# A change to a kernel

A Trainium2 kernel in raw Bass. Each change is traced through the code before it is run; then its result is given, and at the end why.

## The inputs

From the reference program:

~~~python
kernel_name = 'mk_adj_preln_d2_adj_r2_67c38e'
_drawn_inputs = setup_inputs
def setup_inputs(seed: int=0):
    np.random.seed(seed)
    _w = jnp.asarray
    def _rec_inputs():
        import jax
        import jax.numpy as jnp
        _gk = jax.random.key(seed)
        x = -0.006082 + 1.001 * jax.random.normal(jax.random.fold_in(_gk, 1), (8192, 64), jnp.float32)
        _w = (1.0 + jnp.arange(8192, dtype=jnp.float32)) ** (-0.5)
        _w = _w / _w.mean()
        _pij = jnp.clip(0.000244141 * _w[:, None] * _w[None, :], 0.0, 1.0)
        _a = jax.random.uniform(jax.random.fold_in(_gk, 2), (8192, 8192)) < _pij
        adj = _a.astype(jnp.int32)
        return (x, adj)
    x, adj = _rec_inputs()
    def _L0_gnn_setup():
        import jax, jax.numpy as jnp
        import numpy as np
        ALPHA = 0.2
        NEG_INF = -9000000000000000.0
        key = jax.random.key(seed)
        k1, k2, k3, k4 = jax.random.split(key, 4)
        N, F_IN, F_OUT = (512, 64, 64)
        h = jax.random.normal(k1, (N, F_IN), dtype=jnp.float32)
        adj = jax.random.randint(k2, (N, N), 0, 2, dtype=jnp.int32)
        lim_W = 1.414 * np.sqrt(6.0 / (F_IN + F_OUT))
        W = jax.random.uniform(k3, (F_IN, F_OUT), minval=-lim_W, maxval=lim_W, dtype=jnp.float32)
        lim_a = 1.414 * np.sqrt(6.0 / (2 * F_OUT + 1))
        a = jax.random.uniform(k4, (2 * F_OUT, 1), minval=-lim_a, maxval=lim_a, dtype=jnp.float32)
        return {'h': h, 'adj': adj, 'W': W, 'a': a}
    _L0_gnn_all = _L0_gnn_setup()
    _L0_gnn_in = {k: v for k, v in _L0_gnn_all.items() if k in ('W', 'a')}
    del _L0_gnn_all
    def _L1_gnn_setup():
        import jax, jax.numpy as jnp
        import numpy as np
        ALPHA = 0.2
        MASK_VAL = -9000000000000000.0
        key = jax.random.key(seed)
        k1, k2, k3 = jax.random.split(key, 3)
        N, D = (4096, 64)
        h = jax.random.normal(k1, (N, D), dtype=jnp.float32)
        adj = jax.random.randint(k2, (N, N), 0, 2, dtype=jnp.int32)
        a = jax.random.normal(k3, (2 * D, 1), dtype=jnp.float32) * (1.414 / np.sqrt(D))
        return {'h': h, 'adj': adj, 'a': a}
    _L1_gnn_all = _L1_gnn_setup()
    _L1_gnn_in = {k: v for k, v in _L1_gnn_all.items() if k in ('a',)}
    del _L1_gnn_all
    return {'x': x, 'adj': adj, 'L0_gnn_W': _L0_gnn_in['W'], 'L0_gnn_a': _L0_gnn_in['a'], 'L1_gnn_a': _L1_gnn_in['a']}
def setup_inputs(seed=0):
    import zlib
    import numpy as np
    out = dict(_drawn_inputs(seed))
    spreads = {}
    factors = {}
    for name, (base, spread) in spreads.items():
        noise = np.random.default_rng([zlib.crc32(name.encode()), seed]).standard_normal(out[name].shape)
        drawn = base * np.exp(spread * noise) if base else spread * noise
        out[name] = jnp.asarray(drawn.astype(out[name].dtype))
    for name, factor in factors.items():
        out[name] = (out[name] * factor).astype(out[name].dtype)
    return out
~~~

## The kernel

This version passes the check below. Parts that the changes do not touch are left out, as marked.

~~~python
import concourse.bass as bass
from concourse import mybir
from contextlib import ExitStack
F32 = mybir.dt.float32
F16 = mybir.dt.float16
I32 = mybir.dt.int32
U32 = mybir.dt.uint32
I16 = mybir.dt.int16
ALU = mybir.AluOpType
ACT = mybir.ActivationFunctionType
AX = mybir.AxisListType
P = 128
# ... lines 13 to 21 left out
RING = 4
# ... lines 23 to 33 left out
def chunks_of(t):
    return sum(c for _, c in units_of(t))
def groups_of(t):
    return -(-chunks_of(t) // 4)
# ... lines 38 to 52 left out
class Tile:
    def __init__(self, t, i=0):
        def so_far(of, tiles=None, per_turn=RING):
            return sum(of(k) for k in (range(t) if tiles is None else tiles)) + i * (per_turn * of(t))
        self.static, self.t = t, i * RING + t
        self.par, self.ring = t % 2, t % RING
        self.pair = i * (RING // 2) + t // 2
        self.units, self.chunks, self.groups = units_of(t), chunks_of(t), groups_of(t)
        self.segments, self.levels = segments_of(t), levels_of(t)
        self.slots = 8 * sum(r for r, _ in self.units)
        self.chunk = so_far(chunks_of)
        self.unit = so_far(lambda k: len(units_of(k)))
        self.segment = so_far(lambda k: len(segments_of(k)))
        self.group = so_far(groups_of)
        self.group_static = sum(groups_of(k) for k in range(t))
        self.ring_chunks = so_far(chunks_of, range(t % RING, t, RING), 1)
        self.take_step = so_far(take_steps)
        self.score_step = so_far(score_steps)
    def groups_until(self, back):
        return self.group - sum(groups_of(k) for k in range(self.static - back + 1, self.static))
# ... lines 73 to 75 left out
    def back(self, k):
        return Tile(self.s - k, self.i) if 0 <= self.s - k < self.tiles else None
def each_step(eng, tiles, lag, step, start=0):
    first = -(-(HEAD + lag) // RING) * RING
    for s in range(start, first):
        step(Window(s, 0, tiles))
    with eng.Fori(0, (tiles - first) // RING) as i:
        for s in range(first, first + RING):
            step(Window(s, i, tiles))
    for s in range(tiles, tiles + lag):
        step(Window(s, 0, tiles))
def gat_kernel(nc, x_d, adj_d, w_d, a0_d, a1_d, out_d):
    N, D = x_d.shape
    NT = N // P
    WORDS = N // BITS
    HALF = N // 2
    TAIL = NT - HEAD
# ... lines 93 to 99 stand in the diff
    BELOW = max((levels_of(0) - 1) * 8 * word_rounds_of(0),
                max(levels_of(t) * 8 * word_rounds_of(t) for t in range(1, NT)))
    R = D + 2
    RG = D + 1
    SZ = NT * D
    PIECES = 4
    PT = NT // PIECES
    table_d = [nc.dram_tensor(f"table{n}", (N, RG), F32, kind="Internal").ap() for n in range(2)]
    s2_d = [nc.dram_tensor(f"s2_{n}", (N, 1), F32, kind="Internal").ap() for n in range(2)]
    x1_d = nc.dram_tensor("x1_scratch", (P, SZ), F32, kind="Internal").ap()
    ctx = ExitStack()
    with ctx:
        def sb(name, shape, dt=F32):
# ... lines 113 to 118 stand in the diff
        signs = [sb(f"signs{b}", [P, HALF], F16) for b in range(2)]
        table = sb("table", [P, NT * R])
        table3 = by_tile(table[:, :], R)
        x_all = sb("x_all", [P, SZ])
# ... lines 123 to 125 left out
        big_scores = agg[:, SZ - C0 * P:SZ]
        identity = sb("identity", [P, P])
        weights = sb("weights", [P, BITS * P], F16)
        before = sb("before", [P, P])
# ... lines 130 to 153 left out
        edge_f = sb("edge_f", [P, C0])
# ... lines 155 to 157 left out
        middle = sb("middle", [P, NU])
        half_count = sb("half_count", [P, NU])
        reach = sb("reach", [P, NU])
# ... lines 161 to 173 stand in the diff
        no_edge = sb("no_edge", [P, 2])
        rec = sb("rec", [P, 2])
        acc = sb("acc", [P, RING * D])
        acc3 = by_tile(acc[:, :])
        probsT = [sb(f"probsT{b}", [P, 512]) for b in range(2)]
# ... lines 179 to 189 left out
        a_row = sb("a_row", [P, 2 * D])
        stat = sb("stat", [P, 5 * NT])
        den_all = sb("den_all", [P, NT])
# ... lines 193 to 199 stand in the diff
        dense_scores = adj[0][:, :].bitcast(F32)
        def ps(name, shape):
            return ctx.enter_context(nc.psum_tensor(name, shape, F32))
        packed = [ps(f"packed{b}", [P, WORDS]) for b in range(2)]
        starts_ps, edges_ps, s2T_ps = ps("starts_ps", [P, 512]), ps("edges_ps", [P, 512]), ps("s2T_ps", [P, 512])
        s2_ps, turned_ps, sum_ps = ps("s2_ps", [P, 512]), ps("turned_ps", [P, 512]), ps("sum_ps", [P, 512])
        hT_ps = [turned_ps, s2T_ps]
# ... lines 207 to 215 left out
        gates = sem("gate")
# ... lines 217 to 224 left out
        class Table:
            def __init__(self, n):
# ... lines 227 to 229 left out
                self.step, self.act, self.var, self.root, self.h = (
                    s("dve_step"), s("act_step"), s("var_made"), s("root_made"), s("h_made"))
                self.wT_ps, self.wT, self.wa_ps, self.wa = s("wT_ps"), s("wT"), s("wa_ps"), s("wa")
                self.hT_ps, self.hT, self.rows_ps, self.rows = s("hT_ps"), s("hT"), s("rows_ps"), s("rows")
                self.mean_ps, self.mean, self.stored = s("mean_ps"), s("mean"), s("stored")
        class Attention:
            def __init__(self, n):
# ... lines 237 to 240 left out
                self.index_copied, self.rows_in = s("index_copied"), [s(f"rows_in{r}") for r in range(RING)]
# ... lines 242 to 244 left out
                self.masked, self.dve, self.shifted, self.probs = (
                    s("masked"), s("dve_score_step"), s("shifted"), s("probs_made"))
                self.turned, self.turned_copied, self.group_summed = (
                    s("turned"), s("turned_copied"), s("group_summed"))
                self.copied = s("sums_copied")
        class Dense:
            def __init__(self, n, spare=None):
# ... lines 252 to 254 left out
                self.s2, self.adj, self.dve, self.shifted, self.probs = (
                    s("s2"), s("adj_in"), s("dve_step"), s("shifted"), s("probs"))
                self.turned, self.copied, self.summed, self.done = s("turned"), s("copied"), s("summed"), s("done")
# ... lines 258 to 262 left out
        class Steps:
# ... lines 264 to 268 left out
            def wait(self):
                self.eng.wait_ge(self.s, self.base + self.n)
                if self.gated:
                    gate(self.eng)
            def __call__(self, ins):
                self.inc(ins)
                self.wait()
        def gate(eng):
            eng.sem_inc(gates, 1)
# ... lines 278 to 286 left out
        adj_tail = adj_d[HEAD * P:N, :].rearrange("(p t) n -> t p n", p=P)
        def rows_dma(eng, to_dram, ap_d, ap3, s):
            for part, view in ((slice(0, HEAD), head_of(ap_d)), (slice(HEAD, NT), tail_of(ap_d))):
# ... lines 290 to 296 stand in the diff
        def _(sp):
            def load_tile(w):
                cur = w.back(0)
                if cur:
                    if cur.static >= 2:
# ... lines 302 to 309 stand in the diff
                        dst = head_of(table_d[1])[:, done.static:done.static + 2, :]
                    else:
                        dst = tail_of(table_d[1])[:, bass.ds(w.i * RING + (done.static - HEAD), 2), :]
                    sp.dma_start(dst, src).then_inc(pair_out, 16)
            def dense_loads(L, B):
                sp.wait_ge(B.rows, NT // 4)
# ... lines 316 to 320 left out
                for t in range(HEAD):
                    if t:
                        sp.wait_ge(L.done, t)
                    sp.dma_start(adj[0][:, :], adj_head[t]).then_inc(L.adj, 16)
                with sp.Fori(0, TAIL) as i:
                    sp.wait_ge(L.done, i + HEAD)
# ... lines 327 to 333 left out
                         ).then_inc(w_in, 16)
            def step(w):
                load_tile(w)
# ... lines 337 to 343 stand in the diff
            with sp.If(dense < 1):
                def store(w):
                    done = w.back(3)
                    if done and w.s % RING == RING - 1:
                        sp.wait_ge(out_pairs, done.pair + 2)
                        src = x3[:, bass.ds(done.t, RING), :]
                        if done.static < HEAD:
                            dst = head_of(out_d)[:, done.static:done.static + RING, :]
                        else:
                            dst = tail_of(out_d)[:, bass.ds(w.i * RING + (done.static - HEAD), RING), :]
                        sp.dma_start(dst, src).then_inc(out_in, 16)
                each_step(sp, NT, 3, store)
                sp.wait_ge(out_in, NT // RING * 16)
# ... lines 357 to 372 left out
        def _(pool):
# ... lines 374 to 389 left out
            def gather(L, cur):
                if cur.static >= RING:
                    pool.wait_ge(L.group_summed, cur.groups_until(RING))
                G.tensor_copy(index[cur.ring][:, 0:cur.chunks], col(index_all, cur.chunk, cur.chunks)
                              ).then_inc(L.index_copied, 1)
                pool.wait_ge(L.index_copied, cur.t + 1)
                gate(pool)
                for c in range(cur.chunks):
                    G.indirect_dma_start(
                        rows[cur.ring][:, c * RG:(c + 1) * RG], None, table_d[L.n],
                        bass.IndirectOffsetOnAxis(ap=index[cur.ring][:, c:c + 1], axis=0)
                    ).then_inc(L.rows_in[cur.ring], 16)
            def reach_of(cur):
# ... lines 403 to 407 left out
                gate(pool)
# ... lines 409 to 412 left out
            def sums(a):
                c = Steps(pool, pool_1, a.pair * 3, gated=True)
                wide = (P, 2, D)
                r = a.ring
                pool.wait_ge(recs, a.pair + 1)
                gate(pool)
                if a.static >= 2:
                    pool.wait_ge(x1_made, a.pair)
                    gate(pool)
                G.tensor_tensor(by_tile(pair_a[:, :]), acc3[:, r:r + 2, :],
                                rec[:, :].unsqueeze(2).to_broadcast(wide), ALU.mult).then_inc(pool_1, 1)
                G.tensor_tensor(by_tile(pair_b[:, :]), no_edge[:, :].unsqueeze(2).to_broadcast(wide),
                                mean_row[0][:, :].unsqueeze(1).to_broadcast(wide), ALU.mult
                                ).then_inc(pool_1, 1)
                c.n = 2
                c.wait()
                c(G.tensor_tensor(pair_a[:, :], pair_a[:, :], pair_b[:, :], ALU.add))
                G.tensor_scalar(pair_b[:, :], pair_a[:, :], 0.0, None, ALU.min).then_inc(neg_made, 1)
            def residual(a):
                c = Steps(pool, pool_2, a.pair * 3, gated=True)
                pool.wait_ge(exp_made, a.pair + 1)
                gate(pool)
                c.inc(G.tensor_scalar(pair_b[:, :], pair_b[:, :], -1.0, None, ALU.add))
                c(G.tensor_scalar(pair_a[:, :], pair_a[:, :], 0.0, None, ALU.max))
                c(G.tensor_tensor(pair_a[:, :], pair_a[:, :], pair_b[:, :], ALU.add))
                G.tensor_tensor(tiles_of(x3, a.t, 2), by_tile(pair_a[:, :]), tiles_of(x3, a.t, 2), ALU.add
                                ).then_inc(x1_made, 1)
            def normal(a):
                c = Steps(pool, pool_3, a.pair * 9, gated=True)
                v, z, wide = pair_s[:, 0:2], pair_s[:, 2:4], (P, 2, D)
                root = root2[a.ring // 2][:, :]
# ... lines 444 to 450 stand in the diff
                c(G.tensor_tensor(z, root, root, ALU.mult))
                c(G.tensor_tensor(z, z, v, ALU.mult))
                c(G.tensor_scalar(z, z, -0.5, 1.5, ALU.mult, ALU.add))
                c(G.tensor_tensor(z, z, root, ALU.mult))
                c(G.tensor_tensor(by_tile(pair_h[:, :]), by_tile(pair_h[:, :]),
                                  z.unsqueeze(2).to_broadcast(wide), ALU.mult))
                c(G.tensor_scalar(pair_h[:, :], pair_h[:, :], 0.0, None, ALU.max))
                G.tensor_copy(table3[:, bass.ds(a.t, 2), 0:D], by_tile(pair_h[:, :])).then_inc(h_made, 1)
                c(G.tensor_tensor(h_sum[:, :], h_sum[:, :], pair_h[:, :], ALU.add))
            def step(w):
                if w.back(1):
                    reach_of(w.back(1))
                cur = w.back(2)
# ... lines 464 to 481 stand in the diff
                pool.wait_ge(pair_out, NT // 2 * 16)
                each_step(pool, NT, RING, step2)
        @block.scalar
        def _(act):
            A = nc.scalar
            def roots(B, k, n):
                at = slice(k * (NT // n), (k + 1) * (NT // n))
                act.wait_ge(B.var, k + 1)
                A.activation(stat[:, NT:2 * NT][:, at], stat[:, 0:NT][:, at], ACT.Ln, bias=eps[:, :]
                             ).then_inc(B.act, 1)
                act.wait_ge(B.act, k + 1)
                A.activation(stat[:, 2 * NT:3 * NT][:, at], stat[:, NT:2 * NT][:, at], ACT.Exp, scale=-0.5
                             ).then_inc(B.root, 1)
            def turn_weights(B):
                act.wait_ge(B.wT_ps, 1)
                A.copy(wT[:, :], sum_ps[0:D, 0:D]).then_inc(B.wT, 1)
                act.wait_ge(B.wa_ps, 1)
                A.copy(w_sb[:, D:R], sum_ps[0:D, 64:66]).then_inc(B.wa, 1)
            def make_table(B, quads):
                for q in quads:
# ... lines 502 to 504 left out
                    A.copy(hT[q % 2][:, :], hT_ps[q % 2][0:D, :]).then_inc(B.hT, 1)
                    act.wait_ge(B.rows_ps, q + 1)
                    four = slice(4 * q, 4 * q + 4)
                    if B.layer == 0:
                        A.copy(table3[:, four, :], by_tile(rows_ps[q % 2][:, 0:4 * R], R)).then_inc(B.rows, 1)
                    else:
                        A.copy(table3[:, four, D:R], by_tile(rows_ps[q % 2][:, 0:8], 2)).then_inc(B.rows, 1)
            def mean(B):
                act.wait_ge(B.mean_ps, 1)
                A.copy(mean_row[B.layer][:, :], sum_ps[:, 0:D]).then_inc(B.mean, 1)
            def cast(cur, h):
                if h == 0:
                    act.wait_ge(adj_in[cur.par], cur.pair * 16 + 16)
                    if cur.static >= 2:
                        act.wait_ge(counted, cur.t - 1)
                if cur.static >= 1:
                    act.wait_ge(packs, cur.t * 2 - 1 + h)
                gate(act)
                A.activation(signs[h][:, :], adj[cur.par][:, h * HALF:(h + 1) * HALF], ACT.Sign,
                             accum_out=degree[cur.par][:, h:h + 1]).then_inc(casts, 1)
            def probs(L, t):
                act.wait_ge(L.shifted, t.t + 1)
                if t.static >= RING:
                    if L.n == 0:
                        act.wait_ge(recs, t.pair - 1)
                    else:
                        act.wait_ge(out_pairs, t.pair - 1)
                gate(act)
                sc = scores_of(t)
                A.activation(sc, sc, ACT.Exp, bias=shift[t.par][:, :],
                             accum_out=den[:, t.ring:t.ring + 1]).then_inc(L.probs, 1)
            def copy_s2(L, t, k):
                n = t.segments[k][3]
                act.wait_ge(L.s2T_turned, t.segment + (k + 1))
                A.copy(s2T[0:n, :], s2T_ps[0:n, 0:P]).then_inc(L.s2T_made, 1)
            def slopes(L, t, k):
                u, c0, e0, n = t.segments[k]
                g, w = t.segment + k, n * P
                if t.static or k:
                    act.wait_ge(L.masked, g)
                act.wait_ge(L.s2_spread, g + 1)
                gate(act)
                A.activation(slope[:, 0:w], s2_ps[:, 0:w], ACT.Identity, bias=col(s1_slope[L.n], t.t),
# ... lines 548 to 583 stand in the diff
                        act.wait_ge(pool_3, a.pair * 9 - 9)
                    gate(act)
                    A.activation(root, aggr[a.ring // 2][:, :].rearrange("p (t v) -> p t v", v=2)[:, :, 1],
                                 ACT.Ln, bias=eps[:, :]).then_inc(act_r, 1)
                    act.wait_ge(act_r, a.pair + 1)
                    A.activation(root, root, ACT.Exp, scale=-0.5).then_inc(root_made, 1)
            def step2(w):
                L = layers[1]
                cur, t1 = w.back(0), w.back(1)
                if cur:
                    copy_s2(L, cur, 0)
                if t1:
                    probs(L, t1)
                if cur:
                    slopes(L, cur, 0)
                    for k in range(1, len(cur.segments)):
# ... lines 600 to 606 stand in the diff
                    gate(act)
                    A.activation(dense_scores, dense_scores, ACT.Exp, bias=shift[0][:, :],
                                 accum_out=den[:, 0:1]).then_inc(L.probs, 1)
            act.preload_act_table_set("natural_log_exp_and_others")
# ... lines 611 to 619 left out
            for k in range(PIECES // 2, PIECES):
                roots(B, k, PIECES)
            make_table(B, range(NT // 8, NT // 4))
            mean(B)
# ... lines 624 to 630 stand in the diff
                act.wait_ge(row_made, NT // 2)
                A.mul(s1_slope[1][:, :], s1[1][:, :], ALPHA).then_inc(s1_made, 1)
                act.wait_ge(h_mean, 1)
                A.copy(mean_row[1][:, :], sum_ps[:, 0:D]).then_inc(h_total, 1)
                act.wait_ge(s1_made, 3)
                each_step(act, NT, 1, step2)
            with act.If(dense > 0):
                for L, B in zip(dense_layers, dense_tables):
# ... lines 639 to 644 left out
                    if L.n == 0:
                        act.wait_ge(L.neg, 1)
                        A.activation(exp_b, exp_b, ACT.Exp).then_inc(L.exp, 1)
        @block.vector
        def _(dve):
            V = nc.vector
            def make_consts():
# ... lines 652 to 655 left out
                for t in range(HEAD):
                    for _, chunks in units_of(t):
                        c.inc(V.memset(room[:, at:at + 1], float(chunks * P)))
# ... lines 659 to 666 left out
                c.wait()
                return c.n
            def normalise(B, k, n, src3, centred3, square3, out3):
                at, m = slice(k * (NT // n), (k + 1) * (NT // n)), NT // n
                c = Steps(dve, B.step, 12 * k)
# ... lines 672 to 691 left out
            def take(cur):
                c = Steps(dve, dve_t, cur.take_step)
                rounds = word_rounds_of(cur.static)
                n, levels = 8 * rounds, cur.levels
                dve.wait_ge(packs, cur.t * 2 + 2)
                c(V.scalar_tensor_tensor(out=keys[:, :], in0=packed[cur.par][:, :], scalar=float(WORDS),
                                         in1=word_no[:, :], op0=ALU.mult, op1=ALU.add))
                src = keys
                for r in range(rounds):
                    best = found[:, 8 * r:8 * r + 8]
                    gate(dve)
                    c(V.max(best, src[:, :]))
                    if r < rounds - 1:
                        gate(dve)
# ... lines 706 to 716 left out
                for level in range(levels):
                    if cur.static == 0:
# ... lines 719 to 728 left out
                c.wait()
                m = (levels - (cur.static == 0)) * n
                c(V.tensor_scalar(lower[:, 0:m], lower[:, 0:m], 0.25, None, ALU.max))
                last_rounds = cur.units[-1][0]
                at = n if cur.static == 0 else 0
                for r in range(last_rounds):
                    best = ranked[:, at + 8 * r:at + 8 * r + 8]
                    gate(dve)
                    c(V.max(best, lower[:, 0:m]))
                    if r < last_rounds - 1:
                        gate(dve)
                        c(V.match_replace(lower[:, 0:m], best, lower[:, 0:m], 0.25))
                n = cur.slots
                pairs = values[cur.par][:, 0:2 * n].rearrange("p (k v) -> p k v", v=2)
# ... lines 743 to 746 left out
                if cur.static >= 2:
                    dve.wait_ge(edged, cur.unit - len(units_of(cur.static - 1)))
# ... lines 749 to 754 left out
                c.wait()
# ... lines 756 to 760 left out
                d = degree[cur.par]
                V.scalar_tensor_tensor(out=col(missed, cur.t), in0=d[:, 0:1], scalar=d[:, 1:2],
                                       in1=found_n, op0=ALU.add, op1=ALU.subtract).then_inc(counted, 1)
                assert c.n == take_steps(cur.static), (cur.static, c.n, take_steps(cur.static))
            def index_of(t):
                dve.wait_ge(edged, t.unit + len(t.units))
                if t.static:
                    dve.wait_ge(indexed, t.t)
                n = t.chunks
# ... lines 770 to 774 left out
            def place_of(cur):
# ... lines 776 to 779 left out
                for u, (r, chunks) in enumerate(cur.units):
                    if cur.static or u:
                        dve.wait_ge(edged, cur.unit + u)
                    V.tensor_scalar(place[:, 0:8 * r + chunks * P],
                                    edge_no[:, KMAX - 8 * r:KMAX + chunks * P],
                                    col(first_all, cur.unit + u), None, ALU.is_equal).then_inc(placed, 1)
            def score(L, cur):
                c = Steps(dve, L.dve, cur.score_step)
                sc = scores_of(cur)
                for k, (u, c0, e0, n) in enumerate(cur.segments):
                    g, w = cur.segment + k, n * P
                    dve.wait_ge(L.slope_made, g + 1)
                    V.scalar_tensor_tensor(out=leaky[:, 0:w], in0=s2_ps[:, 0:w], scalar=col(s1[L.n], cur.t),
                                           in1=slope[:, 0:w], op0=ALU.add, op1=ALU.max
                                           ).then_inc(L.s2_read, 1)
# ... lines 795 to 802 stand in the diff
                    V.tensor_tensor_reduce(
                        out=sc[:, c0 * P:c0 * P + w], in0=leaky[:, 0:w], in1=mask[:, 0:w], scale=1.0,
                        scalar=FLOOR, op0=ALU.add, op1=ALU.max, accum_out=top[:, k:k + 1]
# ... lines 806 to 808 left out
                if len(cur.segments) > 1:
                    m = top[:, 7:8]
                    c(V.tensor_reduce(m, top[:, 0:len(cur.segments)], AX.X, ALU.max))
                if cur.static >= 2:
                    dve.wait_ge(L.probs, cur.t - 1)
                V.tensor_scalar(shift[cur.par][:, :], m, -1.0, None, ALU.mult).then_inc(L.shifted, 1)
                dve.wait_ge(L.shifted, cur.t + 1)
                assert c.n == score_steps(cur.static) - 0, (cur.static, c.n)
            def copy_sum(L, t):
                dve.wait_ge(L.group_summed, t.group + t.groups)
                if L.n == 0 and t.static >= RING:
                    dve.wait_ge(neg_made, t.pair - 1)
                V.tensor_copy(acc3[:, t.ring:t.ring + 1, :], sum_ps[:, 0:D].unsqueeze(1)
                              ).then_inc(L.copied, 1)
            def reciprocals(a, s, pairs_done):
                d = den[:, a.ring:a.ring + 2]
# ... lines 825 to 827 left out
            def variance(a):
                dve.wait_ge(x1_made, a.pair + 1)
                if a.static >= 4:
                    dve.wait_ge(pool_3, a.pair * 9 - 9)
                for k in range(2):
                    V.bn_stats(stats[:, 6 * k:6 * k + 6], x3[:, bass.ds(a.t + k, 1), :]).then_inc(dve_v, 1)
                dve.wait_ge(dve_v, a.pair * 3 + 2)
                gate(dve)
                V.bn_aggr(aggr[a.ring // 2][:, 0:2], stats[:, 0:6]).then_inc(dve_v, 1)
                V.bn_aggr(aggr[a.ring // 2][:, 2:4], stats[:, 6:12]).then_inc(var_made, 1)
                dve.wait_ge(var_made, a.pair + 1)
            def dot(a):
                dve.wait_ge(h_made, a.pair + 1)
                for k in range(2):
                    for j, out in enumerate((s1[1][:, bass.ds(a.t + k, 1)],
                                             table3[:, bass.ds(a.t + k, 1), D])):
                        ins = V.scalar_tensor_tensor(
                            out=dots[:, :].unsqueeze(1), in0=table3[:, bass.ds(a.t + k, 1), 0:D], scalar=1.0,
                            in1=a_row[:, j * D:(j + 1) * D].unsqueeze(1), op0=ALU.mult, op1=ALU.mult,
                            accum_out=out)
                        if (k, j) == (1, 1):
                            ins.then_inc(row_made, 1)
                            dve.wait_ge(row_made, a.pair + 1)
                        else:
                            ins.then_inc(dve_d, 1)
                            dve.wait_ge(dve_d, a.pair * 3 + (2 * k + j + 1))
            def step(w):
                L = layers[0]
                if w.back(0):
                    take(w.back(0))
                if w.back(3):
# ... lines 859 to 876 stand in the diff
                c = Steps(dve, dve_f)
                dve.wait_ge(counted, NT)
                dve.wait_ge(firsts, NT)
# ... lines 880 to 892 left out
            def finish(a):
                wide = (P, 2, D)
                c = Steps(dve, out_step, a.pair * 6)
                c.wait() if a.static else None
# ... lines 897 to 899 left out
                c.inc(V.tensor_tensor(by_tile(pair_a[:, :]), acc3[:, a.ring:a.ring + 2, :],
# ... lines 901 to 908 left out
            def step2(w):
# ... lines 910 to 912 left out
                if w.back(1):
                    copy_sum(L, w.back(1))
# ... lines 915 to 917 left out
            def dense_attend(L):
# ... lines 919 to 921 left out
                with dve.Fori(0, NT) as i:
# ... lines 923 to 925 left out
                    for k in range(N // BLK):
# ... lines 927 to 931 left out
                        gate(dve)
# ... lines 933 to 939 left out
                    for q in range(NT // 4):
                        dve.wait_ge(L.turned, i * (NT // 4) + (q + 1))
                        V.tensor_copy(probsT[0][:, :], turned_ps[:, :]).then_inc(L.copied, 1)
# ... lines 943 to 945 left out
                    c.wait()
                    dve.sem_inc(L.done, 1)
# ... lines 948 to 957 left out
                c(V.tensor_tensor(agg[:, :], agg[:, :], exp_b, ALU.add))
            make_consts()
            dve.wait_ge(x_in, 32)
# ... lines 961 to 967 stand in the diff
                dve.wait_ge(h_total, 1)
                each_step(dve, NT, 2, step2)
            with dve.If(dense > 0):
# ... lines 971 to 993 left out
        def _(pe):
# ... lines 995 to 1001 left out
            def make_table(B, quads, pieces):
                rhs, n = (w_sb[:, :], R) if B.layer == 0 else (a_sb[:, 2:4], 2)
                for q in quads:
                    pe.wait_ge(B.h, q * pieces // (NT // 4) + 1)
                    if q >= 2:
                        pe.wait_ge(B.hT, q - 1)
# ... lines 1008 to 1012 left out
                    pe.wait_ge(B.hT, q + 1)
                    if q >= 2:
                        pe.wait_ge(B.rows, q - 1)
                    for k in range(4):
                        last = T.matmul(rows_ps[q % 2][:, n * k:n * k + n], hT[q % 2][:, k * P:(k + 1) * P],
                                        rhs, start=True, stop=True)
                    last.then_inc(B.rows_ps, 1)
            def mean(B):
                pe.wait_ge(B.rows, NT // 4)
# ... lines 1022 to 1025 left out
            def words_of(cur, h):
                pe.wait_ge(casts, cur.t * 2 + (h + 1))
                if h == 0 and cur.static >= 2:
                    pe.wait_ge(counted, cur.t - 1)
                for b in range(BITS // 2):
                    bit = h * (BITS // 2) + b
                    last = T.matmul(packed[cur.par][:, :], weights[:, bit * P:(bit + 1) * P],
# ... lines 1033 to 1035 left out
            def starts(t):
                pe.wait_ge(counted, t.t + 1)
                nu = len(t.units)
                T.matmul(starts_ps[:, 0:nu], before[:, :], col(count_all, t.unit, nu), start=True,
                         stop=True).then_inc(summed, 1)
            def pack_edges(t):
                slot, chunk = 0, 0
                for u, (r, chunks) in enumerate(t.units):
                    pe.wait_ge(placed, t.unit + (u + 1))
                    for c in range(chunks):
                        at = 2 * (chunk + c)
                        for k in range(8 * r):
                            src = 8 * r - k + c * P
                            last = T.matmul(edges_ps[:, at:at + 2], place[:, src:src + P],
                                            values[t.par][:, 2 * (slot + k):2 * (slot + k) + 2],
# ... lines 1051 to 1053 left out
                    chunk += chunks
            def turn_s2(L, t, k):
                u, c0, e0, n = t.segments[k]
                if k == 0:
                    pe.wait_ge(L.rows_in[t.ring], (t.ring_chunks + t.chunks) * 16)
                if t.static or k:
                    pe.wait_ge(L.s2T_made, t.segment + k)
                s2 = by_tile(rows[t.ring][:, c0 * RG:(c0 + n) * RG], RG)[:, :, D]
                T.transpose(s2T_ps[0:n, 0:P], s2, identity[:, :]).then_inc(L.s2T_turned, 1)
            def spread_s2(L, t, k):
                n = t.segments[k][3]
                pe.wait_ge(L.s2T_made, t.segment + (k + 1))
                if t.static or k:
# ... lines 1067 to 1071 left out
            def turn_probs(L, t, k):
                if k == 0:
                    pe.wait_ge(L.probs, t.t + 1)
                if t.static or k:
                    pe.wait_ge(L.turned_copied, t.group + k)
                chunks, _ = place_of_group(t, k)
                sc = scores_of(t)
                for c in chunks:
                    last = T.transpose(turned_ps[:, (c % 4) * P:(c % 4 + 1) * P],
                                       sc[:, c * P:(c + 1) * P], identity[:, :])
                last.then_inc(L.turned, 1)
            def sum_rows(L, t):
                for k in range(t.groups):
                    if k:
                        turn_probs(L, t, k)
                    chunks, buffer = place_of_group(t, k)
                    pe.wait_ge(L.turned_copied, t.group + (k + 1))
                    if k == 0 and t.static:
                        pe.wait_ge(L.copied, t.t)
                    for c in chunks:
                        last = T.matmul(sum_ps[:, 0:D], buffer[:, (c % 4) * P:(c % 4 + 1) * P],
                                        rows[t.ring][:, c * RG:c * RG + D], start=(c == 0),
                                        stop=(c == t.chunks - 1))
# ... lines 1095 to 1117 stand in the diff
                if cur:
                    turn_s2(L, cur, 0)
                    spread_s2(L, cur, 0)
                if t1:
                    turn_probs(L, t1, 0)
                if cur:
                    for k in range(1, len(cur.segments)):
                        turn_s2(L, cur, k)
                        spread_s2(L, cur, k)
                if t1:
                    sum_rows(L, t1)
# ... lines 1129 to 1132 left out
            def dense_attend(L):
                with pe.Fori(0, NT) as i:
                    pe.wait_ge(L.probs, i + 1)
                    for q in range(NT // 4):
                        for k in range(4):
                            last = T.transpose(turned_ps[:, k * P:(k + 1) * P],
                                               chunk_of(dense_scores, 4 * q + k), identity[:, :])
                        last.then_inc(L.turned, 1)
                        pe.wait_ge(L.copied, i * (NT // 4) + (q + 1))
                        for k in range(4):
                            c = 4 * q + k
                            last = T.matmul(sum_ps[:, 0:D], probsT[0][:, k * P:(k + 1) * P],
# ... lines 1145 to 1151 left out
            first = Window(0, 0, NT).back(0)
            pe.wait_ge(dve_c, 3 + sum(len(units_of(t)) for t in range(HEAD)) + 1 + BITS)
            words_of(first, 0)
            words_of(first, 1)
# ... lines 1156 to 1162 stand in the diff
            pe.wait_ge(flag_made, 1)
            dense = pe.value_load(flag[0:1, 0:1], min_val=0, max_val=1)
            with pe.If(dense < 1):
                pe.wait_ge(pool_3, NT // 2 * 9)
# ... lines 1167 to 1171 left out
                each_step(pe, NT, 1, step2)
# ... lines 1173 to 1193 left out
~~~

## The check

Each version is built for the chip and then run in the instruction-level simulator with its race detector on. The run must end, and the outputs must be finite and agree with the reference within bounds. A version can fail by a data race, a semaphore race, a deadlock, NaN or inf, wrong values, a read of memory that it has not written, or a refusal by the build. The simulator fills memory that was never written with NaN and refuses most reads of bytes that still belong to an earlier tile. The race detector takes semaphore waits and drains, with what follows from them, as order. Queue order serves between TensorE's matmuls and transposes, except in the row-tile case below; on another engine it does not order a compute instruction's write after an earlier compute instruction's read, whatever the distance. It also counts as data races, when nothing orders them, two engines on one PSUM bank and 32-partition quadrant, reads included; two matmuls from different row tiles of one tiling mode into one bank and quadrant; and two Pool instructions in which different Q7 cores both read or both write the same 16 partitions, the cores being counted from each operand's start partition. A wait on an engine's compute instruction covers its earlier compute instructions. Most reads of SBUF or PSUM bytes last written under another tensor's name are refused, padding included.

## Change 1, to the kernel above

~~~diff
--- before.py
+++ after.py
@@ -93,7 +93,6 @@
     NCH = sum(chunks_of(t) for t in range(NT))
     NU = sum(len(units_of(t)) for t in range(NT))
     C0 = chunks_of(0)
-    CMAX = max(chunks_of(t) for t in range(1, NT))
     KMAX = max(8 * r for t in range(NT) for r, _ in units_of(t))
     EMAX = P * max(c for t in range(NT) for _, c in units_of(t))
     SLOTS = Tile(0).slots
@@ -113,6 +112,8 @@
             return ctx.enter_context(nc.sbuf_tensor(name, shape, dt))
         def sem(name):
             return ctx.enter_context(nc.semaphore(name))
+        def chunks_in(ring, start):
+            return max(chunks_of(t) for t in range(start, NT) if t % RING == ring)
         def by_tile(ap, width=D):
             return ap.rearrange("p (t d) -> p t d", d=width)
         adj = [sb(f"adj{b}", [P, N], I32) for b in range(2)]
@@ -161,13 +162,13 @@
         index_all = sb("index_all", [P, NCH], U32)
         fault = sb("fault", [P, 4])
         flag = sb("flag", [1, 1], I32)
-        index = [sb(f"index{r}", [P, C0 if r == 0 else CMAX], U32) for r in range(RING)]
-        rows = [sb(f"rows{r}", [P, (C0 if r == 0 else CMAX) * RG]) for r in range(RING)]
+        index = [sb(f"index{r}", [P, chunks_in(r, 0)], U32) for r in range(RING)]
+        rows = [sb(f"rows{r}", [P, chunks_in(r, 0) * RG]) for r in range(RING)]
         s2T = sb("s2T", [SEG, P])
         slope = sb("slope", [P, SEG * P])
         mask = sb("mask", [P, SEG * P])
         leaky = sb("leaky", [P, SEG * P])
-        scores = [sb(f"scores{b}", [P, CMAX * P]) for b in range(2)]
+        scores = [sb(f"scores{r}", [P, chunks_in(r, 1) * P]) for r in range(RING)]
         top = sb("top", [P, 8])
         shift = [sb(f"shift{b}", [P, 1]) for b in range(2)]
         den = sb("den", [P, RING])
@@ -193,7 +194,7 @@
         w_sb = sb("w_sb", [D, R])
         wT = sb("wT", [D, D])
         a_sb = sb("a_sb", [D, 4])
-        hT = [sb(f"hT{b}", [D, 4 * P]) for b in range(2)]
+        hT = [probsT[b][0:D, :] for b in range(2)]
         bufs = [adj[b][:, k * SZ:(k + 1) * SZ].bitcast(F32) for b in range(2) for k in range(2)]
         x_b, exp_b, centred_b, square_b = bufs
         s2_row = adj[1][:, :].bitcast(F32)
@@ -290,7 +291,7 @@
                 a, b = (view, ap3[:, part, :]) if to_dram else (ap3[:, part, :], view)
                 eng.dma_start(a, b).then_inc(s, 16)
         def scores_of(tile):
-            return big_scores if tile.static == 0 else scores[tile.par][:, 0:tile.chunks * P]
+            return big_scores if tile.static == 0 else scores[tile.ring][:, 0:tile.chunks * P]
         def place_of_group(tile, k):
             return (range(4 * k, min(4 * k + 4, tile.chunks)), probsT[(tile.group_static + k) % 2])
         @block.sync
@@ -302,8 +303,8 @@
                         sp.wait_ge(casts, cur.t * 2 - 2)
                     src = adj_head[w.s] if w.s < HEAD else adj_tail[w.i * RING + (w.s - HEAD)]
                     sp.dma_start(adj[cur.par][:, :], src).then_inc(adj_in[cur.par], 16)
-                done = w.back(16)
-                if done and w.s % 2 == 0:
+                done = w.back(17)
+                if done and w.s % 2:
                     sp.wait_ge(row_made, done.pair + 1)
                     src = table3[:, bass.ds(done.t, 2), 0:RG]
                     if done.static < HEAD:
@@ -337,7 +338,7 @@
                 if w.s == 2:
                     sp.wait_ge(first_table.rows, NT // 4)
                     rows_dma(sp, True, table_d[0], table3[:, :, 0:RG], first_table.stored)
-            each_step(sp, NT, 16, step)
+            each_step(sp, NT, 17, step)
             sp.wait_ge(pair_out, NT // 2 * 16)
             sp.wait_ge(flag_made, 1)
             dense = sp.value_load(flag[0:1, 0:1], min_val=0, max_val=1)
@@ -444,7 +445,8 @@
                 mean, var = (aggr[a.ring // 2][:, :].rearrange("p (t v) -> p t v", v=2)[:, :, k] for k in range(2))
                 pool.wait_ge(root_made, a.pair + 1)
                 gate(pool)
-                c.wait()
+                if a.static:
+                    c.wait()
                 c.inc(G.tensor_tensor(by_tile(pair_h[:, :]), tiles_of(x3, a.t, 2),
                                       mean.unsqueeze(2).to_broadcast(wide), ALU.subtract))
                 c.inc(G.tensor_scalar(v, var, EPS, None, ALU.add))
@@ -464,18 +466,18 @@
                 if cur:
                     pool.wait_ge(indexed, cur.t + 1)
                     gather(layers[0], cur)
-                if w.s % 2 == 0 and w.back(8):
-                    residual(w.back(8))
-                if w.s % 2 == 0 and w.back(6):
-                    sums(w.back(6))
-                if w.s % 2 and w.back(11):
-                    normal(w.back(11))
+                if w.s % 2 and w.back(9):
+                    residual(w.back(9))
+                if w.s % 2 and w.back(7):
+                    sums(w.back(7))
+                if w.s % 2 == 0 and w.back(12):
+                    normal(w.back(12))
             def step2(w):
                 if w.back(0):
                     gather(layers[1], w.back(0))
             make_consts()
             pool.wait_ge(first_table.stored, 32)
-            each_step(pool, NT, 12, step)
+            each_step(pool, NT, 13, step)
             pool.wait_ge(flag_made, 1)
             dense = pool.value_load(flag[0:1, 0:1], min_val=0, max_val=1)
             with pool.If(dense < 1):
@@ -548,36 +550,41 @@
                              scale=ALPHA).then_inc(L.slope_made, 1)
                 A.activation(mask[:, 0:w], edge_no[:, KMAX + e0:KMAX + e0 + w], ACT.Abs,
                              bias=col(middle, t.unit + u)).then_inc(L.distance_made, 1)
-            def copy_turned(L, t):
-                for k in range(t.groups):
-                    chunks, buffer = place_of_group(t, k)
-                    n = len(chunks) * P
-                    act.wait_ge(L.turned, t.group + (k + 1))
-                    if t.group_static + k >= 2:
-                        act.wait_ge(L.group_summed, t.group + k - 1)
-                    gate(act)
-                    A.copy(buffer[:, 0:n], turned_ps[:, 0:n]).then_inc(L.turned_copied, 1)
+            def copy_turned(L, t, k):
+                chunks, buffer = place_of_group(t, k)
+                n = len(chunks) * P
+                act.wait_ge(L.turned, t.group + (k + 1))
+                if t.group_static + k >= 2:
+                    act.wait_ge(L.group_summed, t.group + k - 1)
+                gate(act)
+                A.copy(buffer[:, 0:n], turned_ps[:, 0:n]).then_inc(L.turned_copied, 1)
             def step(w):
                 L = layers[0]
-                cur, t3, t4 = w.back(0), w.back(3), w.back(4)
+                cur, t3, t5 = w.back(0), w.back(3), w.back(5)
                 if cur and w.s:
                     cast(cur, 0)
                     cast(cur, 1)
                 if t3:
                     act.wait_ge(pool_m, t3.t * 4 + 4)
                     gate(act)
-                    for k in range(len(t3.segments)):
+                    copy_s2(L, t3, 0)
+                    slopes(L, t3, 0)
+                if t5:
+                    probs(L, t5)
+                    copy_turned(L, t5, 0)
+                if t3:
+                    for k in range(1, len(t3.segments)):
                         copy_s2(L, t3, k)
                         slopes(L, t3, k)
-                if t4:
-                    probs(L, t4)
-                    copy_turned(L, t4)
-                if w.s % 2 == 0 and w.back(8):
-                    a = w.back(8)
+                if t5:
+                    for k in range(1, t5.groups):
+                        copy_turned(L, t5, k)
+                if w.s % 2 and w.back(9):
+                    a = w.back(9)
                     act.wait_ge(neg_made, a.pair + 1)
                     A.activation(pair_b[:, :], pair_b[:, :], ACT.Exp).then_inc(exp_made, 1)
-                if w.s % 2 and w.back(11):
-                    a = w.back(11)
+                if w.s % 2 == 0 and w.back(12):
+                    a = w.back(12)
                     root = root2[a.ring // 2][:, :]
                     act.wait_ge(var_made, a.pair + 1)
                     if a.static >= 4:
@@ -600,7 +607,8 @@
                         copy_s2(L, cur, k)
                         slopes(L, cur, k)
                 if t1:
-                    copy_turned(L, t1)
+                    for k in range(t1.groups):
+                        copy_turned(L, t1, k)
             def dense_attend(L):
                 with act.Fori(0, NT) as i:
                     act.wait_ge(L.shifted, i + 1)
@@ -624,7 +632,7 @@
             A.mul(s1_slope[0][:, :], table3[:, :, D + 1], ALPHA).then_inc(s1_made, 1)
             A.copy(s1[0][:, :], table3[:, :, D + 1]).then_inc(s1_made, 1)
             act.wait_ge(s1_made, 2)
-            each_step(act, NT, 12, step)
+            each_step(act, NT, 13, step)
             act.wait_ge(flag_made, 1)
             dense = act.value_load(flag[0:1, 0:1], min_val=0, max_val=1)
             with act.If(dense < 1):
@@ -795,8 +803,8 @@
                     dve.wait_ge(L.distance_made, g + 1)
                     c.inc(V.tensor_scalar(mask[:, 0:w], mask[:, 0:w], col(reach, cur.unit + u), MASKED,
                                           ALU.is_gt, ALU.mult))
-                    if k == 0 and cur.static >= 2:
-                        dve.wait_ge(L.turned, cur.groups_until(2))
+                    if k == 0 and cur.static >= RING:
+                        dve.wait_ge(L.turned, cur.groups_until(RING))
                     dve.wait_ge(L.s2_read, g + 1)
                     c.wait()
                     gate(dve)
@@ -859,18 +867,18 @@
                     score(L, w.back(3))
                 if w.back(1):
                     index_of(w.back(1))
-                if w.back(4):
-                    copy_sum(L, w.back(4))
-                if w.s % 2 and w.back(5):
-                    a = w.back(5)
+                if w.back(5):
+                    copy_sum(L, w.back(5))
+                if w.s % 2 == 0 and w.back(6):
+                    a = w.back(6)
                     if a.static >= 2:
                         dve.wait_ge(neg_made, a.pair)
                     reciprocals(a, dve_r, a.pair)
                     V.reciprocal(rec[:, :], rec[:, :]).then_inc(recs, 1)
-                if w.s % 2 and w.back(9):
-                    variance(w.back(9))
-                if w.s % 2 == 0 and w.back(12):
-                    dot(w.back(12))
+                if w.s % 2 == 0 and w.back(10):
+                    variance(w.back(10))
+                if w.s % 2 and w.back(13):
+                    dot(w.back(13))
                 if w.back(0):
                     place_of(w.back(0))
             def judge():
@@ -961,7 +969,7 @@
             for k in range(PIECES):
                 normalise(first_table, k, PIECES, x3, agg3, table3[:, :, 0:D], agg3)
             dve.wait_ge(s1_made, 2)
-            each_step(dve, NT, 12, step)
+            each_step(dve, NT, 13, step)
             judge()
             dense = dve.value_load(flag[0:1, 0:1], min_val=0, max_val=1)
             with dve.If(dense < 1):
@@ -1095,23 +1103,26 @@
                     last.then_inc(L.group_summed, 1)
             def step(w):
                 L = layers[0]
-                cur, t1, t3, t4 = (w.back(k) for k in (0, 1, 3, 4))
+                cur, t1, t3, t5 = (w.back(k) for k in (0, 1, 3, 5))
                 if cur and w.s:
                     words_of(cur, 0)
+                if t1:
+                    starts(t1)
+                if cur and w.s:
                     words_of(cur, 1)
                 if t3:
                     turn_s2(L, t3, 0)
                     spread_s2(L, t3, 0)
+                if t5:
+                    turn_probs(L, t5, 0)
                 if t1:
-                    starts(t1)
                     pack_edges(t1)
                 if t3:
                     for k in range(1, len(t3.segments)):
                         turn_s2(L, t3, k)
                         spread_s2(L, t3, k)
-                if t4:
-                    turn_probs(L, t4, 0)
-                    sum_rows(L, t4)
+                if t5:
+                    sum_rows(L, t5)
             def step2(w):
                 L = layers[1]
                 cur, t1 = w.back(0), w.back(1)
@@ -1156,7 +1167,7 @@
             make_table(B, range(NT // 8, NT // 4), PIECES)
             mean(B)
             pe.wait_ge(B.mean, 1)
-            each_step(pe, NT, 4, step)
+            each_step(pe, NT, 5, step)
             pe.wait_ge(fault_made, 1)
             T.matmul(edges_ps[0:1, 256:257], fault[:, 2:3], fault[:, 3:4], start=True, stop=True
                      ).then_inc(fault_sum, 1)
~~~

### Trace

1. The hunks in order.
- `CMAX` goes; `chunks_in(ring, start)` arrives; `index`, `rows` and `scores` take per-ring widths, and `scores` has four buffers.
- `hT` becomes a view of `probsT[b][0:D, :]`, [64, 512] F32.
- `scores_of` indexes by `tile.ring`.
- SP: table store from back(16) on even steps to back(17) on odd; lag 17.
- Pool: `normal` waits only if `a.static`; residual 8 to 9, sums 6 to 7, normal 11 to 12, parities flipped; lag 13.
- ACT: `copy_turned` per group; layer-0 probs from back(4) to back(5), interleaved with segments; exp back(9), roots back(12); lag 13.
- DVE: `score` waits `L.turned` by RING; copy_sum back(5), reciprocals back(6), variance back(10), dot back(13); lag 13.
- PE: `starts` between `words_of` halves; turn_probs(t5, 0) before pack_edges; sum_rows last; lag 5.

2. Names and widths. `CMAX` is used by `index`, `rows` and `scores`, all changed; other uses would have to be in left-out lines. `chunks_in` uses only `chunks_of`, `NT` and `RING`. For ring 0, `chunks_in(0, 0)` is at least C0, and it covers tiles 4, 8 and so on; rings 1 to 3 cover their own tiles. `scores[0]` starts at tile 1, so it covers tile 4 onward; tile 0 uses `big_scores`. A loop tile of `back(k)` has static in `first-k..first+3-k`, with the same ring as its real number, and the tail tiles repeat a unit shape only if `units_of` is constant past HEAD. The Fori design already requires that. The widths hold.

3. Loop bounds. `first = ceil((HEAD+lag)/4)*4`. HEAD is unprinted, but `done.static < HEAD` with slices of RING makes it a multiple of 4. For lag 17, first = HEAD+20; for 16 it was HEAD+16. NT = 64, so (64-first)/4 stays an integer. In the Fori, back(17) has static at least HEAD+3. `Window.back` gives `Tile(s-k, i)`, so every increment per turn is scaled alike. With lag 5 on PE, first = HEAD+8; back(5) is at least HEAD+3. Semaphore totals still match because each engine peels differently but counts by real tile.

4. Parity. Pairs need an even static. Odd s with back(17), back(9), back(7) and back(13) gives even tiles; even s with back(12), back(6) and back(10) does too. The last pair, 62: back(17) at s = 79 and range end 64+17 = 81, included. Residual at s = 71, normal at 74, dot at 75, with end 77. Sums 69, reciprocals 68, copy_sum 68. All are reached.

5. Could the SP store in the head slice be cut wrong? Tile `w.i*RING + (done.static-HEAD)` is unchanged in form. `row_made >= pair+1` orders the read after dot. Its place in the adj load stream: at s, SP waits for dot of tile s-17, while dot of s-17 comes at DVE step s-4. `cur` at s was already issued. DVE step s-4 needs adj up to s-4, loaded. No cycle there.

6. `hT` on `probsT`. The `hT` of layer 0 is written by ACT in `make_table`, read by PE. PE ends `make_table`, then `mean`, which waits for `B.rows`, and ACT copied rows only after `rows_ps`. ACT's own wait on `rows_ps, q+1` for q = 15 covers all PE reads of `hT`. The first probsT writes come later on ACT: `copy_turned` waits `L.turned`, and the group < 2 exempt from the group wait writes after those waits. PE reads follow `turned_copied`. ACT writes over ACT writes: the last hT write was consumed by PE through `B.hT`, and returned via `rows_ps`, so ordered.
In the dense path, `dense_tables` for layer 0 and 1 rebuild tables in `hT`, and dense_attend has DVE write `probsT[0]`. Does the dense branch run for these inputs? `flag` is fault-driven. Passing inputs presumably take the sparse branch, since the sparse design exists for this distribution, yet the race detector would only see executed code. Even in dense, ACT's next `make_table` writes after its `act.wait_ge(L.neg, 1)`. No printed line shows a failure. As to names: hT is now the same tensor name `probsT`, so the foreign-name read does not arise. Partitions 0:64 with free width 4*P = 512 match. Matmul operand `hT[:, k*P:(k+1)*P]` is 64 partitions at start 0, legal.

7. `score` with RING. Scores buffer of tile t is reused from tile t-4 now. `groups_until(4)` is `group - sum(groups_of(static-3..static-1))`, which is the end of tile t-4's groups. PE transposes up to tile t-4 have finished. Tile 4 replaces nothing (tile 0 used `big_scores`) and is safe. Tiles 1 to 3 write fresh buffers. `big_scores` in `agg` is unchanged. ACT's Exp writes in place on sc before `turned`; the chain covers it.

8. Other two-deep buffers with probs at lag 5. `shift[par]`: `score` for tile t at DVE step t+3 waits `L.probs >= t-1`, meaning tile t-2's probs. Under the change probs(t-2) runs at ACT step (t-2)+5 = t+3. In ACT step t+3, `copy_s2(t3=t,0)` and `slopes(t,0)` come first, then `probs(t-2)`. DVE at step t+3 in `score(t)` needs slope_made for segment 0, then later segments. ACT reaches probs(t-2) before later segments: needs `shifted` of t-2, done two steps earlier, and `recs >= t.pair-1` if static >= 4.
For tile t-2 =: q, recs >= q.pair-1 means pair q.pair-2 reciprocals done. q = 4: pair 2, recs >= 1, pair 0 at DVE step 6. ACT probs(4) is at step 9. DVE then in step 8 or earlier has finished. Good. q odd 5 likewise.

9. Cross-engine in a steady step s, tiles s-3 and s-5. DVE `score(s-3)` segment k needs PE spread k and ACT slopes k. PE order: words(s,0) [casts], starts(s-1) [counted s-1], words(s,1), turn/spread(s-3,0), turn_probs(s-5,0), pack_edges(s-1), other segments, sum_rows(s-5). `turn_probs(s-5,0)` waits `L.probs` of s-5 and `turned_copied >= t.group`, from the prior step. ACT: cast(s), slopes(s-3,0) requires s2_spread 0, done; probs(s-5); copy_turned(s-5,0) waits turned. No cycle.
`pack_edges(s-1)` waits `placed`, made by `place_of(cur)` at DVE step s-1, earlier. DVE step s: take(s) needs packs of s, from PE words(s,1), and counted is made in take(s). PE words(s,0) waits `counted >= s-1`, tile s-2. Then `starts(s-1)` waits counted s, from DVE take(s-1) in step s-1; that step's `take` needed packs(s-1), done in PE step s-1. Fine. `take(s)` waits `edged` until tile s-2, done in PE step s-1.

10. DVE order within step s: take(s), score(s-3), index_of(s-1), copy_sum(s-5), reciprocals. `index_of(s-1)` waits `edged` of s-1, from pack_edges in PE step s, before segments k>=1. But DVE must finish score(s-3) first. PE pack_edges waits `placed` of s-1 for several units; `place_of` waits `edged, cur.unit+u` for unit u > 0, in DVE step s-1. If tile s-1 has two units, unit 1's `place_of` waits for PE to pack its unit 0, in PE step s. In PE step s before that sit words(s,*), starts(s-1), turn_s2(s-3,0), turn_probs(s-5,0).

11. Does that close a cycle for a multi-unit tile u=s-1? DVE is inside step s-1's `place_of` and waits for PE step s. PE's turn_probs(s-5,0) needs ACT probs(s-5), needing shift by DVE step s-2: done. ACT step s needs `cast(s,1)`, which needs packs; `cast(s,0)` waits `counted >= s-1`: tile s-2, done. `slopes(s-3,0)` waits masked of the previous tile, done at DVE step s-1's score(s-4), before place_of. `spread_s2(s-3,0)` likewise waits on tile s-4's reads. ACT `pool_m` for s-3 comes from Pool step s-2. `turned_copied >= group` covers tile s-6. PE thus reaches `pack_edges`. `starts(s-1)` needs counted of s-1, finished in take. For first tile 0 (s = 1): no t3, t5. It closes.

12. `sum_rows` waits `L.copied >= t.t` with t = s-5, from DVE copy_sum(s-6) in step s-1. `copy_sum(t)` for t >= 4 waits `neg_made >= pair-1`: t = 6, pair 3, neg_made 2, pair 1 (tile 2) sums in Pool step 9. DVE step is 11. t = 4: neg_made >= 1, pair 0 sums at Pool step 7; DVE step 9. Pool step 9: gather(tile 7) waits group_summed of tile 3, PE step 8. Residual(0) waits exp_made at ACT step 9.

13. Pool gather in step s is tile s-2, waiting `groups_until(4)`: tile s-6, summed in PE step s-1. Previously s-6 was summed at s-2. PE step s-1's `turn_s2(s-4,0)` needs rows of tile s-4, gathered at Pool step s-2. No loop. DVE's step s-1 needs only gathers through s-4.

14. ACT exp at odd s for tile s-9 waits neg_made from Pool step s-2. Pool at step s: residual(s-9) precedes sums(s-7); `pair_b` is reused after. `recs >= pair+1` from DVE step s-1. DVE reciprocals(s-6) waits `neg_made >= pair`: the pair two tiles earlier, s-8, Pool step s-1. Variance(s-10) waits x1_made from Pool step s-1, residual(s-10). DVE's `pool_3 >= pair*9-9` is pair-2's normal, tile s-14, Pool step s-2. ACT roots(s-12) waits var_made from DVE step s-2; Pool normal follows; dot(s-13) at step s waits h_made from Pool step s-1.

15. `normal`'s `if a.static: c.wait()`. For a.static == 0, base is 0 and n is 0, a wait on >= 0, trivially met. But the `c.wait()` also carries `gate`. The preceding `root_made` wait has its own `gate(pool)`, and the following first op reads x3 and writes `pair_h`, new at tile 0. `make_consts` zeroes or `h_sum` use is separate. When a.static > 0 the wait remains. Gate counts affect only `gates`, and no printed line waits on it.
Is x3 read on Pool ordered after residual's write? `root_made` follows `var_made`, which follows `x1_made`; the gate stays.

16. `den[ring]`: probs(t) rewrites ring slot of t-4, after recs pair-1. t = 5: recs >= 1 covers tiles 0 and 1. `acc` is guarded by neg_made. `rows[ring]` has the group_summed guard. `values[par]` depends on `edged`. `probsT` alternates by group with `group_summed`; ACT `copy_turned(t,0)` at group g waits group_summed >= g-1, i.e. group g-2, summed before.

17. Sizes. Scores go from two CMAX buffers to four; each extra is chunks*512 bytes. The chunk counts and line totals are left out. The `hT` removal frees 4 KiB and narrower rings free more. With `adj` 64 KiB, signs 16 KiB, table 16.5 KiB, x_all and agg 32 KiB, weights, and `rows`, the total cannot be formed.

18. PSUM. `starts_ps` moves between the halves; bank is its own, and `packed` has its own banks, so the accumulation group is not cleared. `starts_ps` rewriting needs DVE/Pool readers of the previous tile: previously after words(s,1). The readers of tile s-2's counts: Pool `reach_of(s-2)` cannot read PSUM, so another engine reads it. DVE `place_of(s-2)` uses `first_all`; its `firsts` writer is in left-out lines, probably ACT or DVE. `take(s-1)` follows any DVE read from step s-2. `starts(t)` itself has one wait, `counted >= t+1`. If DVE does the copying, counted in take(s-1) comes after step s-2's copy, so the order holds by DVE's completion cover. This was the same wait before.

19. Forecast: no printed line yields a fault. The riskiest new access is `hT` as a view of `probsT`, closed by ACT's `rows_ps` wait before its first `copy_turned`; the scores reuse is closed by `groups_until(RING)`. The remaining doubts are the unseen SBUF sum and multi-unit stalls. A pass is the likely outcome.

Verdict before the run: it passes the check (chance of passing: 80 in 100).

### Result

The version passed the check.

## Why change 1 passed

A near version deadlocked:

~~~text
DeadlockException: Deadlock detected!
simulate(): machine quiescent with 40 timeline(s) still parked — deadlock:
  core 0 I-10649: parked on SemWait { wait: SyncWait { sync_type: semaphore, id: 209, ant_name: Some("turned_copied_0"), wait_mode: sem_ge_imm, wait_value: Some(2), wait_reg: None }, receive_overhead_ns: 29 }
  core 0 I-2674: parked on SemWait { wait: SyncWait { sync_type: semaphore, id: 204, ant_name: Some("masked_0"), wait_mode: sem_ge_imm, wait_value: Some(11), wait_reg: None }, receive_overhead_ns: 4 }
[cut]
~~~

From that version to this one (the hunks that bear on the fault; 3 others are left out):

~~~diff
--- before.py
+++ after.py
@@ -162,11 +163,11 @@
         fault = sb("fault", [P, 4])
         flag = sb("flag", [1, 1], I32)
-        index = [sb(f"index{r}", [P, C0 if r == 0 else CMAX], U32) for r in range(RING)]
-        rows = [sb(f"rows{r}", [P, (C0 if r == 0 else CMAX) * RG]) for r in range(RING)]
+        index = [sb(f"index{r}", [P, chunks_in(r, 0)], U32) for r in range(RING)]
+        rows = [sb(f"rows{r}", [P, chunks_in(r, 0) * RG]) for r in range(RING)]
         s2T = sb("s2T", [SEG, P])
         slope = sb("slope", [P, SEG * P])
         mask = sb("mask", [P, SEG * P])
         leaky = sb("leaky", [P, SEG * P])
-        scores = [sb(f"scores{b}", [P, CMAX * P]) for b in range(2)]
+        scores = [sb(f"scores{r}", [P, chunks_in(r, 1) * P]) for r in range(RING)]
         top = sb("top", [P, 8])
         shift = [sb(f"shift{b}", [P, 1]) for b in range(2)]
@@ -291,5 +292,5 @@
                 eng.dma_start(a, b).then_inc(s, 16)
         def scores_of(tile):
-            return big_scores if tile.static == 0 else scores[tile.par][:, 0:tile.chunks * P]
+            return big_scores if tile.static == 0 else scores[tile.ring][:, 0:tile.chunks * P]
         def place_of_group(tile, k):
             return (range(4 * k, min(4 * k + 4, tile.chunks)), probsT[(tile.group_static + k) % 2])
@@ -803,6 +804,6 @@
                     c.inc(V.tensor_scalar(mask[:, 0:w], mask[:, 0:w], col(reach, cur.unit + u), MASKED,
                                           ALU.is_gt, ALU.mult))
-                    if k == 0 and cur.static >= 2:
-                        dve.wait_ge(L.turned, cur.groups_until(2))
+                    if k == 0 and cur.static >= RING:
+                        dve.wait_ge(L.turned, cur.groups_until(RING))
                     dve.wait_ge(L.s2_read, g + 1)
                     c.wait()
~~~

The easiest place to break is the order inside one step. At step s, DVE runs `score` for tile s-3. PE and ACT handle group 0 of tile s-5, then segments k>=1 of tile s-3, then the later groups of tile s-5.

The near version had two `scores` buffers and `dve.wait_ge(L.turned, cur.groups_until(2))`, which asks for every group of tile s-5. Likely at tile 2, DVE held segment 0 until tile 0 was fully turned. ACT parked in `slopes` on `act.wait_ge(L.masked, g)`, the `masked_0` wait for 11. PE parked in `sum_rows` on `turned_copied_0` for 2, because ACT issues `copy_turned` of group 1 only after those slopes. The message names neither engines nor tiles; if this is tile 0, it has at least three groups.

Here `scores[tile.ring]` gives four buffers, and `groups_until(RING)` asks only through tile s-7, whose groups PE turned in step s-2. Tiles below RING skip the wait. In the kernel before the change, the probabilities and row sums of layer 0 ran at `back(4)`, so tile s-5 was finished in PE step s-1 and two buffers sufficed.

The deciding rule comes from the code: a wait may not need work that its peers issue after work needing this instruction.

On a chip. No chip run of this version is shown, and a pass in the simulator leaves that open.

The trace in hindsight. The forecast was right. Step 7 decided it: it read `groups_until(RING)` as ending with tile t-4 and so cleared the reuse of `scores`, but as an overwrite only. Step 9 said "No cycle" without running segments k>=1 of tile s-3 against the later groups of tile s-5, which is where the near version stopped.



Steps 3, 6, 15, 17 and 18 rested partly on left-out lines or a guess: the size of HEAD, the dense path, `make_consts`, the SBUF total and the writer of `first_all`. The pass settles the space total and, for the simulated path, the stalls over units. The dense branch is unresolved, as the result does not say which branch ran.

To carry over. When a pipeline stage is moved one step later and its groups are interleaved with another tile's segments, recheck each buffer-reuse wait: the work it names must be finished in an earlier step or issued ahead of the work that needs the waiting instruction, or the buffers must be deepened together with the wait.
